# A change to a kernel

A Trainium2 kernel in raw Bass. Each change is traced through the code before it is run; then its result is given, and at the end why.

## The inputs

From the reference program:

~~~python
kernel_name = 'mk_adj_resnorm_d4_adj_r2_6e0825'
~~~

The reference program's inputs, by name, type and shape:

~~~text
x: float32 [8, 1024, 64]
adj: float32 [1024, 1024]
L0_gnn_H: float32 [1024, 64]
L0_gnn_W: float32 [64, 64]
L0_gnn_W_ind: float32 [64, 64]
L0_gnn_a_node: float32 [64]
L0_gnn_a_gn: float32 [64]
L0_gnn_a_ge: float32 [64]
L0_gnn_fcW: float32 [64, 128]
L0_gnn_fcb: float32 [128]
L0_gnn_av: float32 [128]
L1_gnn_Wh: float32 [8, 64, 128]
L1_gnn_bh: float32 [8, 128]
L1_gnn_W_out: float32 [1024, 64]
L1_gnn_b_out: float32 [64]
L2_gnn_intervention_value: float32 [1, 64]
L2_gnn_W1: float32 [64, 128]
L2_gnn_b1: float32 [64]
L2_gnn_W2: float32 [64, 64]
L2_gnn_b2: float32 [64]
L3_gnn_W: float32 [64, 64]
L3_gnn_a: float32 [128]
~~~

## The kernel

This version passes the check below. Parts that the changes do not touch are left out, as marked.

~~~python
from contextlib import ExitStack
import numpy as np
import concourse.bass as bass
from concourse import mybir
F32 = mybir.dt.float32
F16 = mybir.dt.float16
BF16 = mybir.dt.bfloat16
I32 = mybir.dt.int32
ACT = mybir.ActivationFunctionType
ALU = mybir.AluOpType
AX = mybir.AxisListType
P = 128
B, N, D = 8, 1024, 64
NT = N // P
HEADS, HID = 8, 128
E = 64
HALF = 512
NEG = -1.0e30
LOWEST = -3.0e38
SPLIT = 4096.0
# ... lines 21 to 23 left out
FREE = 1
class Mem:
    def __init__(self, nc, ctx, tag=""):
        self.nc, self.ctx, self.tag, self.sems = nc, ctx, tag, []
    def sb(self, name, shape, dt=F32):
        return self.ctx.enter_context(self.nc.sbuf_tensor(self.tag + name, shape, dt))
    def ps(self, name, shape, dt=F32):
        return self.ctx.enter_context(self.nc.psum_tensor(self.tag + name, shape, dt))
    def sem(self, name):
        if not self.sems:
            self.ctx.callback(self.clear)
        self.sems.append(self.nc.alloc_semaphore(self.tag + name))
        return self.sems[-1]
# ... lines 37 to 39 left out
def cols(i, width=P):
    return slice(i * width, (i + 1) * width)
def apart(eng, c):
    eng.sem_inc(c["passed"], 1)
def make_constants(nc, c):
    with ExitStack() as ctx:
        m = Mem(nc, ctx)
        zeroed = m.sem("ident_zeroed")
        built = c["built"]
        with nc.Block() as block:
            @block.gpsimd
            def _(pool):
                pool.memset(c["ident"][:, :], 0.0).then_inc(zeroed, 1)
# ... lines 53 to 56 left out
                pool.tensor_copy(c["ident16"][:, :], c["ident"][:, :]).then_inc(built, 1)
                pool.wait_ge(built, 2)
def load(nc, pairs, tag):
    with ExitStack() as ctx:
        loaded = Mem(nc, ctx).sem("loaded_" + tag)
        with nc.Block() as block:
            @block.sync
            def _(sp):
                for dst, src in pairs:
                    sp.dma_start(dst, src).then_inc(loaded, 16)
                sp.wait_ge(loaded, 16 * len(pairs))
def layer_norm(nc, X, tag):
    with ExitStack() as ctx:
# ... lines 70 to 74 left out
        step = m.sem("ln_step" + tag)
        centred = m.sem("ln_centred" + tag)
        squared = m.sem("ln_squared" + tag)
        var_ready = m.sem("ln_var" + tag)
        std_ready = m.sem("ln_std" + tag)
        x = X[:, :, :, :].rearrange("p t b f -> p (t b) f")
        with nc.Block() as block:
            @block.vector
            def _(dve):
                dve.tensor_reduce(out=mean[:, :], in_=x, axis=AX.X, op=ALU.add).then_inc(step, 1)
                dve.wait_ge(step, 1)
                dve.tensor_scalar(out=mean[:, :], in0=mean[:, :], scalar1=1.0 / D, scalar2=None,
                                  op0=ALU.mult).then_inc(step, 1)
                dve.wait_ge(step, 2)
                dve.tensor_tensor(out=x, in0=x, in1=mean[:, :].unsqueeze(2).broadcast_to([P, G, D]),
                                  op=ALU.subtract).then_inc(centred, 1)
                dve.wait_ge(squared, 1)
                dve.tensor_reduce(out=var[:, :], in_=sq[:, :, :], axis=AX.X, op=ALU.add).then_inc(step, 1)
                dve.wait_ge(step, 3)
                dve.tensor_scalar(out=var[:, :], in0=var[:, :], scalar1=1.0 / D, scalar2=EPS,
                                  op0=ALU.mult, op1=ALU.add).then_inc(var_ready, 1)
                dve.wait_ge(std_ready, 1)
                dve.reciprocal(var[:, :], mean[:, :]).then_inc(step, 1)
                dve.wait_ge(step, 4)
                dve.tensor_tensor(out=x, in0=x, in1=var[:, :].unsqueeze(2).broadcast_to([P, G, D]),
                                  op=ALU.mult).then_inc(step, 1)
                dve.wait_ge(step, 5)
# ... lines 102 to 107 left out
def l0_prepare(nc, w, X, st):
    LANES = 2
    with ExitStack() as ctx:
# ... lines 111 to 121 left out
        def lanes(name, shape):
            return [m.sb(f"{name}{l}", shape) for l in range(LANES)]
# ... lines 124 to 136 left out
        def each_lane(eng, steps):
            with eng.Fori(0, B // LANES) as i:
                for step in steps:
                    for l in range(LANES):
                        step(LANES * i + l, l)
        loaded = m.sem("l0_loaded")
        xb_loaded = [m.sem(f"l0_xb_loaded{l}") for l in range(LANES)]
        pro = {k: m.sem("l0_" + k) for k in ("avec", "L_ps", "masks", "avb")}
        S = {k: m.sem("l0_" + k) for k in (
# ... lines 146 to 149 left out
        with nc.Block() as block:
            @block.sync
            def _(sp):
                n = 0
                for dst, src in ((W2[:, 0:D], w["W0"]), (W2[:, D:2 * D], w["W0"]),
# ... lines 155 to 159 left out
                    sp.dma_start(dst, src).then_inc(loaded, 16)
# ... lines 161 to 168 left out
            def _(dve):
                dve.sem_inc(S["batch"], LANES)
# ... lines 171 to 173 left out
                dve.tensor_scalar(out=avec[:, 0, :], in0=ones[0:D, :], scalar1=wvec[:, 0:1], scalar2=None,
                                  op0=ALU.mult).then_inc(pro["avec"], 1)
                dve.tensor_scalar(out=avec[:, 1, :], in0=ones[0:D, :], scalar1=wvec[:, 1:2], scalar2=None,
                                  op0=ALU.mult).then_inc(pro["avec"], 1)
                dve.tensor_scalar(out=avb[:, :], in0=ones[:, :], scalar1=st["av"][:, 0:1], scalar2=None,
                                  op0=ALU.mult).then_inc(pro["avb"], 1)
                dve.tensor_scalar(out=st["av"][:, 1:2], in0=st["av"][:, 0:1], scalar1=-1.0, scalar2=None,
                                  op0=ALU.mult).then_inc(pro["avb"], 1)
                dve.tensor_scalar(out=hT_neg[:, :], in0=hT_neg[:, :], scalar1=0.0, scalar2=NEG,
                                  op0=ALU.is_le, op1=ALU.mult).then_inc(pro["masks"], 1)
                dve.tensor_scalar(out=h_neg[:, :, :], in0=h_neg[:, :, :], scalar1=0.0, scalar2=NEG,
                                  op0=ALU.is_le, op1=ALU.mult).then_inc(pro["masks"], 1)
# ... lines 186 to 189 left out
                def mask_nodes(b, l):
# ... lines 191 to 199 left out
                    dve.tensor_scalar(out=small_[l][:, 1:2], in0=small_[l][:, 0:1], scalar1=-1.0, scalar2=None,
                                      op0=ALU.mult).then_inc(S["nmax"], 1)
                def alpha(b, l):
# ... lines 203 to 205 left out
                    dve.tensor_scalar(out=al_[l][:, :], in0=al_[l][:, :], scalar1=small_[l][:, 3:4], scalar2=None,
                                      op0=ALU.mult).then_inc(S["alpha"], 1)
                def agg(b, l):
                    dve.wait_ge(S["agg_ps"], b + 1)
                    dve.tensor_copy(agT_[l][:, 0, :], psN_[l][:, HALF:HALF + E]).then_inc(S["agg"], 1)
                    dve.tensor_copy(agT_[l][:, 1, :], psN_[l][:, HALF:HALF + E]).then_inc(S["agg"], 1)
                    pairs = psN_[l][:, HALF:HALF + E].rearrange("p (j i) -> p j i", i=2)
                    dve.tensor_copy(st["aggP"][0:D, bass.ds(b, 1), :], pairs[0:D, :, 0].unsqueeze(1)).then_inc(S["agg"], 1)
                    dve.tensor_copy(st["aggP"][D:P, bass.ds(b, 1), :], pairs[D:P, :, 1].unsqueeze(1)).then_inc(S["agg"], 1)
                def edge_elu(b, l):
# ... lines 216 to 220 left out
                    dve.scalar_tensor_tensor(out=he_[l][:, :], in0=ex_[l][:, :], scalar=-1.0, in1=he_[l][:, :],
                                             op0=ALU.add, op1=ALU.min).then_inc(S["he"], 1)
                def beta(b, l):
                    dve.wait_ge(S["beta_t"], b + 1)
                    dve.tensor_scalar(out=al_[l][:, :], in0=al_[l][:, :], scalar1=SPLIT / 2, scalar2=SPLIT / 2,
                                      op0=ALU.mult, op1=ALU.add).then_inc(S["beta32"], 1)
# ... lines 227 to 231 left out
                    dve.tensor_tensor(out=bs_lo, in0=al_[l][E:P, :], in1=bs_lo, op=ALU.subtract).then_inc(S["beta"], 1)
                def coef_logits(b, l):
                    dve.wait_ge(S["se_ps"], b + 1)
                    dve.tensor_tensor(out=alT_[l][:, :, :], in0=h_neg[:, :, :],
                                      in1=psN_[l][:, 0:E].unsqueeze(1).broadcast_to([P, NT, E]),
                                      op=ALU.add).then_inc(S["c_lg"], 1)
# ... lines 238 to 241 left out
                    dve.tensor_tensor(out=alT_[l][:, :, :], in0=alT_[l][:, :, :],
                                      in1=cst_[l][:, 0, :].unsqueeze(2).broadcast_to([P, NT, E]),
                                      op=ALU.subtract).then_inc(S["c_sub"], 1)
                def coef_scale(b, l):
# ... lines 246 to 251 left out
                    dve.tensor_scalar(out=cst_[l][:, 1, :], in0=cst_[l][:, 1, :], scalar1=SPLIT, scalar2=None,
                                      op0=ALU.mult).then_inc(S["c_inv2"], 1)
                    dve.wait_ge(S["c_inv2"], b + 1)
                    twice = lg_[l][:, :].rearrange("p (t k e) -> p t k e", k=2, e=E)
                    for k in range(2):
                        dve.tensor_tensor(out=twice[:, :, k, :], in0=alT_[l][:, :, :],
                                          in1=cst_[l][:, 1, :].unsqueeze(2).broadcast_to([P, NT, E]),
                                          op=ALU.mult).then_inc(S["c_ready"], 1)
                def coef_low(b, l):
                    dve.wait_ge(S["cT_hi"], b + 1)
                    cs_lo = st["CS"][E:P, bass.ds(b, 1), :].squeeze(1)
                    dve.tensor_tensor(out=cs_lo, in0=psN_[l][E:P, :], in1=cs_lo, op=ALU.subtract).then_inc(S["batch"], 1)
                each_lane(dve, [mask_nodes, alpha, agg, edge_elu, beta, coef_logits, coef_scale, coef_low])
            @block.scalar
            def _(act):
                def copy_ht(b, l):
                    act.wait_ge(S["projected"], b + 1)
                    act.activation(lg_[l][:, :], psN_[l][:, :], ACT.Copy, scale=0.2).then_inc(S["slope"], 1)
# ... lines 270 to 286 left out
                def edge_tanh(b, l):
                    act.wait_ge(S["edge_ps"], b + 1)
                    act.activation(small_[l][:, 4:5], psN_[l][:, 0:1], ACT.Copy, scale=0.5).then_inc(S["q"], 1)
                    act.activation(Tse_[l][:, :], psN_[l][:, E:2 * E], ACT.Tanh, bias=st["fcb"][:, 0:1])\
                        .then_inc(S["Tse"], 1)
                def beta(b, l):
                    act.wait_ge(S["q"], b + 1)
                    act.wait_ge(S["projected_g"], b + 1 + LANES)
# ... lines 295 to 299 left out
                def coef_high(b, l):
                    act.wait_ge(S["cT_ps"], b + 1)
                    act.activation(st["CS"][:, bass.ds(b, 1), :].squeeze(1), psN_[l][:, :], ACT.Copy).then_inc(S["cT_hi"], 1)
                each_lane(act, [copy_ht, copy_h, alpha, copy_alpha, edge_exp, edge_tanh, beta, coef_exp, coef_high])
            @block.tensor
            def _(pe):
                pe.sem_inc(S["projected_g"], LANES)
                ident = st["ident"]
# ... lines 308 to 345 left out
                def edge(b, l):
                    pe.wait_ge(S["he"], b + 1)
                    pe.matmul(psN_[l][:, 0:1], agT_[l][0:D, :, :], wvec[:, 2:3], start=True, stop=True)
                    pe.matmul(psN_[l][:, E:2 * E], st["fcW"][:, :], he_[l][0:D, :], start=True, stop=True)\
# ... lines 350 to 353 left out
                def coefs(b, l):
                    pe.wait_ge(S["c_ready"], 2 * b + 2)
                    for t in range(NT):
                        last = pe.transpose(psN_[l][:, cols(t)], lg_[l][:, cols(t)], ident[:, :])
                    last.then_inc(S["cT_ps"], 1)
                each_lane(pe, [project_ht, project_h, project_gate, alpha, agg, edge, edge_score, coefs])
def l0_industry(nc, w, st, adjT, IND):
    with ExitStack() as ctx:
# ... lines 362 to 368 left out
        psY = [m.ps(f"psY{i}", [P, NT, D]) for i in range(2)]
        psI = [m.ps(f"psI{i}", [P, B, D]) for i in range(2)]
        loaded, adj_loaded = m.sem("ind_loaded"), [m.sem("adjrow_loaded0"), m.sem("adjrow_loaded1")]
        adjT_loaded = m.sem("adjT_loaded")
        y_ps, y_ready, ind_ps, ind_ready = (m.sem("ind_" + k) for k in ("y_ps", "y", "ps", "ready"))
        deg_part, deg_ready = m.sem("deg_part"), m.sem("deg_ready")
        with nc.Block() as block:
# ... lines 376 to 385 left out
            def _(dve):
                for t in range(NT):
                    dve.wait_ge(adj_loaded[t % 2], 16 * (t // 2 + 1))
                    dve.tensor_scalar(out=st["neg"][:, t, :], in0=adj[:, t % 2, :], scalar1=0.0, scalar2=NEG,
                                      op0=ALU.is_equal, op1=ALU.mult).then_inc(deg_part, 1)
                    dve.tensor_reduce(out=deg[:, t:t + 1], in_=adj[:, t % 2, :], axis=AX.X, op=ALU.add)\
# ... lines 392 to 416 left out
            def _(act):
                for b in range(B):
                    act.wait_ge(y_ps, b + 1)
                    act.activation(Y[:, :, b, :], psY[b % 2][:, :, :], ACT.Copy).then_inc(y_ready, 1)
                act.wait_ge(deg_ready, 1)
                for t in range(NT):
                    act.wait_ge(ind_ps, t + 1)
                    act.activation(IND[:, t, :, :], psI[t % 2][:, :, :], ACT.Copy, scale=rdeg[:, t:t + 1])\
                        .then_inc(ind_ready, 1)
def l0_edges(nc, st, gT):
# ... lines 427 to 429 left out
    with ExitStack() as ctx:
# ... lines 431 to 437 left out
        psB = [m.ps(f"psB{i}", [P, N]) for i in range(2)]
        psC = m.ps("psCe", [P, N])
        psA = m.ps("psA", [D, N])
        sel = m.sem("sel_step")
        S = {k: m.sem("edge_" + k) for k in ("beta", "coef", "c_copied", "v", "exp", "relu", "elu", "y_even", "y_odd",
# ... lines 443 to 458 left out
        def phases(eng, step):
            def batch(b, first=False, last=False):
                for k in range(RING):
                    step(b, 0, k, k if first else RING)
                with eng.Fori(1, G - 1) as g:
                    for k in range(RING):
                        step(b, g, k, RING)
                for k in range(RING):
                    step(b, G - 1, k, RING, last=last)
            batch(0, first=True)
            with eng.Fori(1, B - 1) as b:
                batch(b)
            batch(B - 1, last=True)
        with nc.Block() as block:
            @block.gpsimd
            def _(pool):
# ... lines 475 to 483 left out
                def weigh(g, k, first=False):
                    pool.wait_ge(S["elu"], RING * g + k + 1)
                    pool.wait_ge(S["c_copied"], RING // 2 * g + k // 2 + 1)
                    if not first:
                        pool.wait_ge(S["summed"], RING * (g - 1) + k + 1)
                    pool.tensor_tensor(out=y[:, k, :], in0=ex[:, k, :], in1=cc[:, :], op=ALU.mult)\
                        .then_inc(S["y_odd"], 1)
                weigh(0, 1, True)
                weigh(0, 3, True)
                with pool.Fori(1, B * G) as g:
                    weigh(g, 1)
                    weigh(g, 3)
            @block.tensor
            def _(pe):
                pe.wait_ge(sel, 6)
                def gates(b, g, k):
                    b, j, _ = place(b, g, k)
                    for hf in range(2):
                        last = pe.matmul(psB[k % 2][:, cols(hf, HALF)], SEL[:, bass.ds(2 * j, 2), :],
                                         st["BS"][:, b, cols(hf, HALF)], start=True, stop=True)
                    last.then_inc(S["beta"], 1)
                def coefs(b, g, k):
                    b, j, _ = place(b, g, k)
                    for hf in range(2):
                        last = pe.matmul(psC[:, cols(hf, HALF)], SEL[:, bass.ds(2 * j, 2), :],
                                         st["CS"][:, b, cols(hf, HALF)], start=True, stop=True)
                    last.then_inc(S["coef"], 1)
                def add_up(b, g, k):
# ... lines 512 to 517 left out
                    for hf in range(2):
                        last = pe.matmul(psA[:, cols(hf, HALF)], SUM[:, :], y[:, k % RING, cols(hf, HALF)],
                                         start=first, stop=final)
                    last.then_inc(S["summed"], 1)
                def step(b, g, k, s, last=False):
                    if not (last and k >= 1):
                        pe.wait_ge(S["v"], count(b, g, k + 1))
                        gates(b, g, k + 3)
                    if k % 2:
                        pe.wait_ge(S["y_even"], halves(b, g, k - 1))
                    elif s > 1:
                        pe.wait_ge(S["c_copied"], halves(b, g, k - 1))
                    coefs(b, g, k)
                    if s >= 3:
                        if isinstance(g, int) and g == 0 and k == 3 and s == RING:
                            pe.wait_ge(S["g"], b)
                        add_up(b, g, k - 3)
# ... lines 535 to 538 left out
                phases(pe, step)
# ... lines 540 to 542 left out
            def _(dve):
                def gate(b, g, k):
                    dve.wait_ge(S["beta"], count(b, g, k))
                    b, j, _ = place(b, g, k)
                    dve.scalar_tensor_tensor(out=v[:, k % RING, :], in0=st["hT"][:, b, :],
                                             scalar=st["aggP"][:, b, bass.ds(j, 1)], in1=psB[k % 2][:, :],
                                             op0=ALU.subtract, op1=ALU.mult).then_inc(S["v"], 1)
                def elu(b, g, k):
                    dve.wait_ge(S["relu"], count(b, g, k))
                    dve.scalar_tensor_tensor(out=ex[:, k, :], in0=ex[:, k, :], scalar=-1.0, in1=v[:, k, :],
                                             op0=ALU.add, op1=ALU.min).then_inc(S["elu"], 1)
                def weigh(b, g, k, s):
                    dve.wait_ge(S["elu"], count(b, g, k))
                    dve.wait_ge(S["coef"], count(b, g, k))
                    if s >= RING:
                        dve.wait_ge(S["summed"], count(b, g, k - RING))
                    dve.tensor_tensor(out=y[:, k, :], in0=ex[:, k, :], in1=psC[:, :], op=ALU.mult)\
                        .then_inc(S["y_even"], 1)
                def step(b, g, k, s, last=False):
                    if k % 2:
                        weigh(b, g, k - 1, s)
                    if not (last and k >= 2):
                        gate(b, g, k + 2)
                    elu(b, g, k)
                gate(0, 0, 0)
                gate(0, 0, 1)
                phases(dve, step)
            @block.scalar
            def _(act):
                def exps(b, g, k, early=False):
                    act.wait_ge(S["v"], count(b, g, k))
                    if not early:
                        if k % 2:
                            act.wait_ge(S["y_odd"], halves(b, g, k - RING))
                        else:
                            act.wait_ge(S["y_even"], halves(b, g, k - RING))
                    bb, j, _ = place(b, g, k)
                    agg = st["aggP"][:, bb, bass.ds(j, 1)]
                    act.activation(ex[:, k % RING, :], v[:, k % RING, :], ACT.Exp, bias=agg).then_inc(S["exp"], 1)
                    act.activation(v[:, k % RING, :], v[:, k % RING, :], ACT.Relu, bias=agg).then_inc(S["relu"], 1)
                def copy_sum(b):
                    act.wait_ge(S["summed"], J * b + J)
                    apart(act, st)
                    act.activation(gT[:, bass.ds(b, 1), :].squeeze(1), psA[:, :], ACT.Copy).then_inc(S["g"], 1)
                def step(b, g, k, s, last=False):
                    if k % 2 == 0 and s > 1:
                        act.wait_ge(S["coef"], count(b, g, k - 1))
                        if s >= RING:
                            act.wait_ge(S["y_odd"], halves(b, g, k - 3))
                        act.activation(cc[:, :], psC[:, :], ACT.Copy).then_inc(S["c_copied"], 1)
                    if not (last and k == 3):
                        exps(b, g, k + 1, early=s < 3)
                    if isinstance(g, int) and g == 0 and k == 2 and s == RING:
                        copy_sum(b - 1)
                exps(0, 0, 0, early=True)
                phases(act, step)
                act.wait_ge(S["coef"], B * J)
                act.wait_ge(S["y_odd"], B * J // 2 - 1)
# ... lines 601 to 680 stand in the diff
        IND = m.sb("IND", [P, NT, B, D])
        st = dict(c)
        with ExitStack() as inner:
            mi = Mem(nc, inner)
            adjT = mi.sb("adjT0", [P, NT, N])
            l0_industry(nc, w, st, adjT, IND)
        st["fcW"] = m.sb("fcW", [D, P])
        st["fcb"] = m.sb("fcb", [P, 1])
        st["av"] = m.sb("av", [P, 2])
        gT = m.sb("gT", [D, B, N])
        st["hT"] = m.sb("hT", [P, B, N])
        st["BS"] = m.sb("BS", [P, B, N], F16)
        st["CS"] = m.sb("CS", [P, B, N], F16)
        st["aggP"] = m.sb("aggP", [P, B, E // 2])
        l0_prepare(nc, w, X, st)
        l0_edges(nc, st, gT)
        l0_combine(nc, st, X, IND, gT)
TAB = HID + 3 + D
BIAS, SCALE_P, SCALE_N, WOUT = HID, HID + 1, HID + 2, HID + 3
def l1_prepare(nc, w, c, X, st):
    with ExitStack() as ctx:
        m = Mem(nc, ctx)
        WhT = m.sb("WhT", [P, HEADS, 2, D])
        Ms = m.sb("Ms", [P, HEADS, D])
        bh = m.sb("bh", [P, HEADS])
        top = m.sb("top", [P, 4, HEADS])
        psM = m.ps("psM", [P, HEADS, D])
        psX = [m.ps(f"psX{i}", [P, N], F16) for i in range(2)]
        loaded = m.sem("l1_loaded")
        S = {k: m.sem("l1p_" + k) for k in ("x_hi", "x_lo", "m_ps", "m_abs", "m_max", "pow2", "inv", "scale", "ms",
                                            "m_hi", "m_lo", "mask", "xt_ps", "xt_act", "xt_dve")}
        XP, M12, tab = st["XP"], st["M12"], st["tab"]
        with nc.Block() as block:
            @block.sync
            def _(sp):
                for k in range(2):
                    sp.dma_start(WhT[:, :, k, :], w["WhT"]).then_inc(loaded, 16)
                    sp.dma_start(tab[k * D:k * D + D, :, 0:HID], w["Wh"]).then_inc(loaded, 16)
                sp.dma_start(tab[:, :, WOUT:WOUT + D], w["Wout"]).then_inc(loaded, 16)
                sp.dma_start(bh[:, :], w["bh"]).then_inc(loaded, 16)
            @block.vector
            def _(dve):
                x = X[:, :, :, :].rearrange("p t b f -> p (t b) f")
                xp = XP[:, :, :, :].rearrange("p t b f -> p (t b) f")
                dve.tensor_scalar(out=xp[:, :, 0:D], in0=x, scalar1=SPLIT, scalar2=None, op0=ALU.mult)\
                    .then_inc(S["x_hi"], 1)
                dve.wait_ge(S["x_hi"], 1)
                dve.scalar_tensor_tensor(out=xp[:, :, D:2 * D], in0=x, scalar=SPLIT, in1=xp[:, :, 0:D],
                                         op0=ALU.mult, op1=ALU.subtract).then_inc(S["x_lo"], 1)
                dve.wait_ge(S["m_abs"], 1)
                dve.tensor_reduce(out=top[:, 0, :], in_=Ms[:, :, :], axis=AX.X, op=ALU.max).then_inc(S["m_abs"], 1)
                dve.wait_ge(S["m_max"], 1)
                dve.tensor_scalar(out=top[:, 1, :], in0=top[:, 1, :], scalar1=2.0 ** -100, scalar2=None, op0=ALU.max)\
                    .then_inc(S["pow2"], 1)
                dve.wait_ge(S["pow2"], 1)
# ... lines 736 to 740 left out
                dve.tensor_copy(tab[:, :, BIAS], bh[:, :]).then_inc(S["scale"], 1)
                dve.tensor_scalar(out=tab[:, :, SCALE_P], in0=top[:, 2, :], scalar1=2.0 ** -20, scalar2=None,
                                  op0=ALU.mult).then_inc(S["scale"], 1)
                dve.tensor_scalar(out=tab[:, :, SCALE_N], in0=top[:, 2, :], scalar1=-(2.0 ** -20), scalar2=None,
                                  op0=ALU.mult).then_inc(S["scale"], 1)
                dve.wait_ge(S["inv"], 1)
                dve.tensor_scalar(out=top[:, 3, :], in0=top[:, 3, :], scalar1=256.0, scalar2=None, op0=ALU.mult)\
                    .then_inc(S["inv"], 1)
                dve.wait_ge(S["inv"], 2)
                dve.tensor_tensor(out=Ms[:, :, :], in0=psM[:, :, :],
                                  in1=top[:, 3, :].unsqueeze(2).broadcast_to([P, HEADS, D]), op=ALU.mult)\
# ... lines 752 to 755 left out
                dve.tensor_tensor(out=M12[D:P, :, :], in0=Ms[D:P, :, :], in1=M12[D:P, :, :], op=ALU.subtract)\
# ... lines 757 to 783 left out
            def _(act):
                act.wait_ge(S["m_ps"], 1)
                act.activation(Ms[:, :, :], psM[:, :, :], ACT.Abs).then_inc(S["m_abs"], 1)
                for b in range(B):
                    act.wait_ge(S["xt_ps"], b + 1)
                    act.activation(st["XT1"][D:P, b, :], psX[b % 2][0:D, :], ACT.Copy).then_inc(S["xt_act"], 1)
                    act.activation(st["XT1"][0:D, b, :], psX[b % 2][0:D, :], ACT.Copy).then_inc(S["xt_act"], 1)
def l1_heads(nc, c, st):
    U = B * HEADS
    with ExitStack() as ctx:
        m = Mem(nc, ctx)
        XT1, XT2, XP, M12, H2, tab, ident = (st[k] for k in ("XT1", "XT2", "XP", "M12", "H2", "tab", "ident"))
        neg = c["neg"]
        TQ = [m.sb(f"TQ{q}", [P, TAB]) for q in range(2)]
# ... lines 798 to 804 left out
        EH = [m.sb(f"EH{k}", [P, NT, HALF], F16) for k in range(2)]
        EL = [m.sb(f"EL{k}", [P, NT, HALF], F16) for k in range(2)]
        Rs = m.sb("Rs", [P, HALF])
        OT = m.sb("OT", [P, HALF])
        yb = m.sb("yb", [P, HALF])
        yr = m.sb("yr", [P, HALF])
        psS = [m.ps(f"psS{i}", [P, N]) for i in range(2)]
        psE = [m.ps(f"psE{i}", [P, HALF]) for i in range(2)]
        psA = m.ps("psAtt", [P, HALF])
        psB = m.ps("psBank", [P, HALF])
        psB16 = psB[:, :].bitcast(F16)
        S = {k: m.sem("l1_" + k) for k in (
            "table", "g_ps", "g_hi", "g_lo", "gt_ps", "gt", "scores", "masked", "bias", "exps", "transposed", "hi", "lo",
# ... lines 818 to 820 left out
        with nc.Block() as block:
            @block.gpsimd
            def _(pool):
                def stage(u, q):
                    pool.tensor_copy(TQ[q][:, :], tab[:, u % HEADS, :]).then_inc(S["table"], 1)
                def unit(u, q, first=False, last=False):
                    if not first:
                        pool.wait_ge(S["h2_ps"], 2 * u)
                    if not last:
                        stage(u + 1, 1 - q)
                stage(0, 0)
                unit(0, 0, first=True)
                with pool.Fori(0, U // 2 - 1) as i:
# ... lines 834 to 836 left out
            def _(pe):
# ... lines 838 to 848 left out
                def scores(u, q, t):
                    b, _ = bh(u)
                    for xt, first in ((XT1, True), (XT2, False)):
                        for hf in range(2):
                            last = pe.matmul(psS[t % 2][:, cols(hf, HALF)], GT[q][:, cols(t)], xt[:, b, cols(hf, HALF)],
                                             start=first, stop=not first)
                    last.then_inc(S["scores"], 1)
                def transpose(u, t, first=False):
                    g = NT * u + t
                    pe.wait_ge(S["exps"], g + 1)
                    for k in range(2):
                        if not (first and t == 0):
                            pe.wait_ge(S["lo"], 2 * g - 1 + k)
                        for j in range(4):
                            last = pe.transpose(psE[k][:, cols(j)], Z[:, t % 4, cols(4 * k + j)], ident[:, :])
                        last.then_inc(S["transposed"], 1)
# ... lines 865 to 871 left out
                def spread_sums(i):
                    pe.wait_ge(S["rinv"], i + 1)
                    for t in range(4):
                        last = pe.matmul(psB[:, cols(t)], rinv[:, t:t + 1].broadcast_to([P, P]), ident[:, :],
# ... lines 876 to 957 left out
            def _(act):
                def exps(u, q, t):
                    act.wait_ge(S["bias"], NT * u + t + 1)
                    act.activation(Z[:, t % 4, :], Z[:, t % 4, :], ACT.Exp, bias=nb[:, t % 4:t % 4 + 1],
                                   scale=TQ[q][:, SCALE_P:SCALE_P + 1], accum_out=rs[q][:, t:t + 1])\
                        .then_inc(S["exps"], 1)
                def high(u, t, first=False):
# ... lines 965 to 968 left out
                    for k in range(2):
                        act.wait_ge(S["transposed"], 2 * g + k + 1)
                        act.activation(EH[half][:, 4 * k:4 * k + 4, cols(t % 4)],
                                       psE[k][:, :].rearrange("p (j n) -> p j n", n=P), ACT.Copy).then_inc(S["hi"], 1)
                def g_high(u):
                    act.wait_ge(S["g_ps"], u + 1)
                    act.activation(gg[:, :, 0:D], psB[:, :].rearrange("p (t f) -> p t f", f=D), ACT.Copy,
                                   scale=1.0 / SPLIT).then_inc(S["g_hi"], 1)
                def g_copy(u, q):
                    act.wait_ge(S["gt_ps"], u + 1)
                    act.activation(GT[q][:, :], psB16, ACT.Copy).then_inc(S["gt"], 1)
                def copy_sums(i):
                    act.wait_ge(S["r_ps"], i + 1)
                    act.activation(Rs[:, :], psB[:, :], ACT.Copy, scale=1.0 / SPLIT).then_inc(S["r_copied"], 1)
# ... lines 983 to 1017 left out
            def _(dve):
                def mask(u, q, t):
# ... lines 1020 to 1028 left out
                    dve.tensor_scalar(out=nb[:, t % 4:t % 4 + 1], in0=mx[:, t % 4:t % 4 + 1],
                                      scalar1=TQ[q][:, SCALE_N:SCALE_N + 1], scalar2=LN_PEAK,
                                      op0=ALU.mult, op1=ALU.add).then_inc(S["bias"], 1)
                def low(u, t):
                    g = NT * u + t
                    half = t // 4
                    for k in range(2):
                        dve.wait_ge(S["hi"], 2 * g + k + 1)
                        dve.tensor_tensor(out=EL[half][:, 4 * k:4 * k + 4, cols(t % 4)],
                                          in0=psE[k][:, :].rearrange("p (j n) -> p j n", n=P),
                                          in1=EH[half][:, 4 * k:4 * k + 4, cols(t % 4)],
                                          op=ALU.subtract).then_inc(S["lo"], 1)
# ... lines 1041 to 1048 left out
                def scale(i):
                    dve.wait_ge(S["r_copied"], i + 1)
                    dve.wait_ge(S["o_ps"], i + 1)
                    dve.tensor_tensor(out=OT[:, :], in0=psA[:, :], in1=Rs[:, :], op=ALU.mult).then_inc(S["o_scaled"], 1)
                def lrelu(i):
                    dve.wait_ge(S["y_biased"], i + 1)
                    dve.scalar_tensor_tensor(out=yr[:, :], in0=yb[:, :], scalar=0.01, in1=yb[:, :],
                                             op0=ALU.mult, op1=ALU.max).then_inc(S["y"], 1)
                def add_h2(i, u, half):
# ... lines 1058 to 1060 left out
                    dve.tensor_tensor(out=dst, in0=dst, in1=psB[:, 0:4 * D].rearrange("p (t f) -> p t f", f=D),
                                      op=ALU.add).then_inc(S["h2"], 1)
# ... lines 1063 to 1099 left out
def attention(nc, c, X, kind, src, wts):
    dot = kind == "dot"
    AHEAD = 2 if dot else 3
    with ExitStack() as ctx:
        m = Mem(nc, ctx, kind + "_")
        neg, ident = c["neg"], c["ident"]
# ... lines 1106 to 1126 left out
        S = {k: m.sem("at_" + k) for k in (
# ... lines 1128 to 1136 left out
        with nc.Block() as block:
            @block.gpsimd
            def _(pool):
                def stage(b, q):
                    pool.tensor_copy(Xb[q][:, :, :], src[:, :, b, :]).then_inc(S["staged"], 1)
                def add_x(b):
                    pool.wait_ge(S["o3"], b + 1)
                    pool.tensor_tensor(out=X[:, :, b, :], in0=X[:, :, b, :], in1=o2[:, :, :], op=ALU.add)\
                        .then_inc(S["x"], 1)
# ... lines 1146 to 1155 left out
                pool.sem_inc(S["x"], FREE)
# ... lines 1157 to 1160 left out
            def _(pe):
# ... lines 1162 to 1165 left out
                def prepare_x(b, q, half, first=False):
                    if half == 0:
                        pe.wait_ge(S["staged"], b + 1)
# ... lines 1169 to 1254 left out
            def _(act):
                def copy_t(b, q, half):
                    act.wait_ge(S["t_ps"], 2 * b + half + 1)
                    act.activation(Tb[q][:, cols(half, HALF)], psV[0:D, :], ACT.Copy).then_inc(S["t"], 1)
# ... lines 1259 to 1262 left out
                def exps(b, q, t, early=False):
                    g = NT * b + t
                    r = t % 4
                    act.wait_ge(S["bias"], g + 1)
# ... lines 1267 to 1308 left out
            def _(dve):
# ... lines 1310 to 1314 left out
                def mask(b, q, t):
# ... lines 1316 to 1325 left out
                    if dot:
                        dve.wait_ge(S["masked"], g + 1)
                        dve.tensor_scalar(out=nb[:, t % 4, 0:1], in0=mx[:, r], scalar1=-1.0, scalar2=None, op0=ALU.mult)\
                            .then_inc(S["bias"], 1)
                def bias_1(b, q, t):
# ... lines 1331 to 1336 left out
                    dve.tensor_scalar(out=na[:, r], in0=mx[:, r], scalar1=e1[q][:, t, 0:1], scalar2=-1.0,
                                      op0=ALU.add, op1=ALU.mult).then_inc(S["na"], 1)
                def bias_2(b, q, t):
                    r = slice(t % 4, t % 4 + 1)
                    dve.wait_ge(S["na"], NT * b + t + 1)
                    dve.scalar_tensor_tensor(out=nm[:, r], in0=na[:, r], scalar=0.2, in1=na[:, r],
                                             op0=ALU.mult, op1=ALU.min).then_inc(S["nm"], 1)
                def bias_3(b, q, t):
                    dve.wait_ge(S["nm"], NT * b + t + 1)
                    dve.tensor_scalar(out=nb[:, t % 4, :], in0=e1[q][:, t, :], scalar1=nm[:, t % 4:t % 4 + 1],
                                      scalar2=None, op0=ALU.add).then_inc(S["bias"], 1)
# ... lines 1348 to 1361 left out
                def finish(b):
# ... lines 1363 to 1367 left out
                    else:
                        dve.wait_ge(S["oexp"], b + 1)
                        dve.tensor_scalar(out=oe[:, :, :], in0=oe[:, :, :], scalar1=1.0, scalar2=-1.0, op0=ALU.min,
                                          op1=ALU.add).then_inc(S["o2"], 1)
                    dve.wait_ge(S["o2"], b + 1)
                    dve.wait_ge(S["x"], b + FREE)
                    apart(dve, c)
                    if dot:
                        dve.scalar_tensor_tensor(out=o2[:, :, :], in0=oe[:, :, :], scalar=0.01, in1=oe[:, :, :],
                                                 op0=ALU.mult, op1=ALU.max).then_inc(S["o3"], 1)
                    else:
                        dve.scalar_tensor_tensor(out=o2[:, :, :], in0=o[:, :, :], scalar=0.0, in1=oe[:, :, :],
                                                 op0=ALU.max, op1=ALU.add).then_inc(S["o3"], 1)
# ... lines 1381 to 1423 left out
def layer1(nc, w, c, X):
    with ExitStack() as ctx:
# ... lines 1426 to 1428 left out
        with ExitStack() as inner:
            mi = Mem(nc, inner)
            st = dict(c, H2=H2, XT1=mi.sb("XT1", [P, B, N], F16), XT2=mi.sb("XT2", [P, B, N], F16),
                      XP=mi.sb("XP", [P, NT, B, 2 * D], F16), M12=mi.sb("M12", [P, HEADS, D], F16),
# ... lines 1433 to 1437 left out
def layer2(nc, w, c, X):
    STEPS, PAIRS = 3, B // 2
    with ExitStack() as ctx:
# ... lines 1441 to 1449 left out
        psE, psH, psT, psN = (m.ps(k, [P, N]) for k in ("psE2", "psH2", "psT2", "psN2"))
        zeroed, copied, loaded = m.sem("l2_zeroed"), m.sem("l2_copied"), m.sem("l2_loaded")
        adj_loaded = m.sem("l2_adj_loaded")
        S = {k: m.sem("l2_" + k) for k in ("vt0_ps", "vt0", "eff_ps", "eff", "h_ps", "h", "v_ps", "vt", "v")}
        with nc.Block() as block:
# ... lines 1455 to 1459 left out
            def _(sp):
# ... lines 1461 to 1464 left out
                for k in range(2):
                    blk = slice(k * D, k * D + D)
                    for dst, src in ((W1a[blk, blk], w["W1T"][0:D, :]), (W1b[blk, blk], w["W1T"][D:2 * D, :]),
                                     (W2[blk, blk], w["W2T"]), (b1[blk, :], w["b1"]), (b2[blk, :], w["b2"]),
                                     (b2r[:, k, :], w["b2row"].partition_broadcast(P))):
                        sp.dma_start(dst, src).then_inc(loaded, 16)
# ... lines 1471 to 1476 left out
            def _(dve):
                dve.sem_inc(S["v"], FREE)
                dve.tensor_copy(V[:, :, :, :], X[:, :, :, :]).then_inc(copied, 1)
                dve.wait_ge(loaded, 16 * 20)
                for p in range(PAIRS):
                    dve.wait_ge(S["vt0_ps"], p + 1)
                    dve.tensor_copy(VT[:, p, :], (psE, psH, psT, psN)[p][:, :]).then_inc(S["vt0"], 1)
                with dve.Fori(0, STEPS) as s:
                    for p in range(PAIRS):
                        i = PAIRS * s + p
                        dve.wait_ge(S["v_ps"], i + 1 + FREE)
                        dve.tensor_scalar(out=VT[:, p, :], in0=psT[:, :], scalar1=b2[:, 0:1], scalar2=None, op0=ALU.add)\
                            .then_inc(S["vt"], 1)
                        dve.tensor_tensor(out=V[:, :, 2 * p:2 * p + 2, :].rearrange("p t b f -> p t (b f)"),
                                          in0=psN[:, :].rearrange("p (t c) -> p t c", c=P),
                                          in1=b2r[:, :, :].rearrange("p b f -> p (b f)").unsqueeze(1)
                                          .broadcast_to([P, NT, P]), op=ALU.add).then_inc(S["v"], 1)
                dve.wait_ge(S["v"], STEPS * PAIRS + FREE)
                dve.tensor_tensor(out=X[:, :, :, :].rearrange("p t b f -> p (t b f)"),
                                  in0=X[:, :, :, :].rearrange("p t b f -> p (t b f)"),
                                  in1=V[:, :, :, :].rearrange("p t b f -> p (t b f)"), op=ALU.add).then_inc(copied, 1)
            @block.tensor
            def _(pe):
                pe.sem_inc(S["v_ps"], FREE)
# ... lines 1501 to 1508 left out
                def effects(s, p):
                    i = PAIRS * s + p
                    pe.wait_ge(S["eff"], i + FREE)
# ... lines 1512 to 1517 left out
                def update(s, p):
                    i = PAIRS * s + p
                    pe.wait_ge(S["eff"], i + 1 + FREE)
# ... lines 1521 to 1524 left out
                def output(s, p):
                    i = PAIRS * s + p
                    pe.wait_ge(S["h"], i + 1)
                    pe.wait_ge(S["v"], i + FREE)
# ... lines 1529 to 1533 left out
                with pe.Fori(0, STEPS) as s:
                    pe.wait_ge(S["v"], PAIRS * s + FREE)
# ... lines 1536 to 1542 left out
            def _(act):
                act.sem_inc(S["eff"], FREE)
                with act.Fori(0, STEPS) as s:
                    for p in range(PAIRS):
                        i = PAIRS * s + p
                        act.wait_ge(S["eff_ps"], i + 1)
                        act.activation(EF[:, :], psE[:, :], ACT.Copy).then_inc(S["eff"], 1)
                        act.wait_ge(S["h_ps"], i + 1)
                        act.wait_ge(S["v_ps"], i + FREE)
                        act.activation(HT[:, :], psH[:, :], ACT.Relu, bias=b1[:, 0:1]).then_inc(S["h"], 1)
def layer3(nc, w, c, X):
    with ExitStack() as ctx:
# ... lines 1555 to 1559 left out
        with ExitStack() as inner:
            mi = Mem(nc, inner)
            psA = mi.ps("psA3", [D, 2, P])
            loaded, ones, rep, a_ps, done = (mi.sem("l3_" + k) for k in ("loaded", "ones", "rep", "a_ps", "a"))
            with nc.Block() as block:
                @block.sync
                def _(sp):
                    for dst, src in ((W3T[:, :], w["W3T"]), (W3[:, :], w["W3"]), (a3[:, :], w["a3"])):
                        sp.dma_start(dst, src).then_inc(loaded, 16)
                @block.vector
                def _(dve):
# ... lines 1571 to 1573 left out
                    for k in range(2):
                        dve.tensor_scalar(out=a3b[:, k, :], in0=a3b[:, k, :], scalar1=a3[:, k:k + 1], scalar2=None,
                                          op0=ALU.mult).then_inc(rep, 1)
# ... lines 1577 to 1587 left out
def build(nc, w, out, layers=(0, 1, 2, 3)):
    with ExitStack() as ctx:
        m = Mem(nc, ctx)
        X = m.sb("X", [P, NT, B, D])
        c = {"ident": m.sb("ident", [P, P]), "ident16": m.sb("ident16", [P, P], F16),
             "built": m.sem("ident_built"), "passed": m.sem("passed"),
# ... lines 1594 to 1602 left out
        stored = m.sem("stored")
        with nc.Block() as block:
            @block.sync
            def _(sp):
                sp.dma_start(out, X[:, :, :, :]).then_inc(stored, 16)
# ... lines 1608 to 1645 left out
~~~

## The check

Each version is built for the chip and then run in the instruction-level simulator with its race detector on. The run must end, and the outputs must be finite and agree with the reference within bounds. A version can fail by a data race, a semaphore race, a deadlock, NaN or inf, wrong values, a read of memory that it has not written, or a refusal by the build. The simulator fills memory that was never written with NaN and refuses most reads of bytes that still belong to an earlier tile.

## Change 1, to the kernel above

~~~diff
--- before.py
+++ after.py
@@ -601,80 +601,112 @@
                 act.activation(cc[:, :], psC[:, :], ACT.Copy).then_inc(S["c_copied"], 1)
                 copy_sum(B - 1)
 def l0_combine(nc, st, X, IND, gT):
+    LANES = 2
     with ExitStack() as ctx:
         m = Mem(nc, ctx)
-        indb = m.sb("indb", [P, NT, D])
-        gb = m.sb("gb", [D, N])
-        indT = m.sb("indT", [D, N])
-        T1 = m.sb("T1", [P, N])
-        T2 = m.sb("T2", [P, N])
-        gN = m.sb("gN", [P, NT, D])
-        d = m.sb("dmix", [P, NT, D])
-        wt = m.sb("wt", [P, NT])
-        psT = m.ps("psT0", [D, N])
-        psGn = m.ps("psGn", [P, NT, D])
-        psF = [m.ps(f"psF{i}", [P, N]) for i in range(2)]
-        psD = m.ps("psD", [P, NT])
-        S = {k: m.sem("comb_" + k) for k in ("staged", "tr", "indT", "fc", "tanh", "diff", "w", "w1", "gN", "d", "d2", "d3", "x")}
+        def lanes(name, shape):
+            return [m.sb(f"{name}{l}", shape) for l in range(LANES)]
+        indb = lanes("indb", [P, NT, D])
+        gb = lanes("gb", [D, N])
+        indT = lanes("indT", [D, N])
+        T1 = lanes("T1", [P, N])
+        T2 = lanes("T2", [P, N])
+        gN = lanes("gN", [P, NT, D])
+        d = lanes("dmix", [P, NT, D])
+        wt = lanes("wt", [P, NT])
+        psF = [m.ps(f"psF{l}", [P, N]) for l in range(LANES)]
+        psGn = [m.ps(f"psGn{l}", [P, NT, D]) for l in range(LANES)]
+        psD = m.ps("psD", [P, LANES, NT])
+        S = {k: m.sem("comb_" + k) for k in ("staged", "tr", "indT", "fc1", "fc2", "tanh1", "tanh2", "diff", "w", "w1",
+                                             "gN", "d", "d2", "d3", "x")}
+        def each_lane(eng, steps):
+            with eng.Fori(0, B // LANES) as i:
+                for step in steps:
+                    for l in range(LANES):
+                        step(LANES * i + l, l)
         with nc.Block() as block:
             @block.gpsimd
             def _(pool):
-                with pool.Fori(0, B) as b:
-                    pool.wait_ge(S["x"], b + FREE)
-                    pool.tensor_copy(indb[:, :, :], IND[:, :, b, :]).then_inc(S["staged"], 1)
-                    pool.tensor_copy(gb[:, :], gT[:, b, :]).then_inc(S["staged"], 1)
+                def stage(b, l):
+                    pool.wait_ge(S["d3"], b + 1)
+                    pool.tensor_copy(indb[l][:, :, :], IND[:, :, b, :]).then_inc(S["staged"], 1)
+                    pool.tensor_copy(gb[l][:, :], gT[:, b, :]).then_inc(S["staged"], 1)
+                each_lane(pool, [stage])
             @block.tensor
             def _(pe):
-                with pe.Fori(0, B) as b:
+                def fc(l, src):
+                    for hf in range(2):
+                        last = pe.matmul(psF[l][:, cols(hf, HALF)], st["fcW"][:, :], src[:, cols(hf, HALF)],
+                                         start=True, stop=True)
+                    return last
+                def turn(b, l):
                     pe.wait_ge(S["staged"], 2 * b + 2)
+                    pe.wait_ge(S["tanh2"], b + 1)
                     apart(pe, st)
                     for t in range(NT):
-                        pe.transpose(psT[:, cols(t)], indb[:, t, :], st["ident"][:, :])
-                        last = pe.transpose(psGn[:, t, :], gb[:, cols(t)], st["ident"][0:D, 0:D])
+                        pe.transpose(psF[l][0:D, cols(t)], indb[l][:, t, :], st["ident"][:, :])
+                        last = pe.transpose(psGn[l][:, t, :], gb[l][:, cols(t)], st["ident"][0:D, 0:D])
                     last.then_inc(S["tr"], 1)
-                    for hf in range(2):
-                        pe.matmul(psF[1][:, cols(hf, HALF)], st["fcW"][:, :], gb[:, cols(hf, HALF)],
-                                  start=True, stop=True)
+                def fc_industry(b, l):
                     pe.wait_ge(S["indT"], b + 1)
-                    for hf in range(2):
-                        last = pe.matmul(psF[0][:, cols(hf, HALF)], st["fcW"][:, :], indT[:, cols(hf, HALF)],
-                                         start=True, stop=True)
-                    last.then_inc(S["fc"], 1)
-                    pe.wait_ge(S["tanh"], 2 * b + 2)
-                    for t in range(NT):
-                        pe.matmul(psD[:, t:t + 1], T1[:, cols(t)], st["av"][:, 0:1], start=True, stop=False)
-                        last = pe.matmul(psD[:, t:t + 1], T2[:, cols(t)], st["av"][:, 1:2], start=False, stop=True)
+                    fc(l, indT[l]).then_inc(S["fc1"], 1)
+                def fc_g(b, l):
+                    pe.wait_ge(S["tanh1"], b + 1)
+                    fc(l, gb[l]).then_inc(S["fc2"], 1)
+                def difference(b, l):
+                    pe.wait_ge(S["tanh2"], b + 1 + LANES)
+                    pe.wait_ge(S["w"], b + 1)
+                    for t in range(NT):
+                        pe.matmul(psD[:, l, t:t + 1], T1[l][:, cols(t)], st["av"][:, 0:1], start=True, stop=False)
+                        last = pe.matmul(psD[:, l, t:t + 1], T2[l][:, cols(t)], st["av"][:, 1:2],
+                                         start=False, stop=True)
                     last.then_inc(S["diff"], 1)
+                each_lane(pe, [turn, fc_industry, fc_g, difference])
             @block.scalar
             def _(act):
-                with act.Fori(0, B) as b:
+                act.sem_inc(S["tanh2"], LANES)
+                act.sem_inc(S["w"], LANES)
+                def copy_industry(b, l):
                     act.wait_ge(S["tr"], b + 1)
-                    act.activation(indT[:, :], psT[:, :], ACT.Copy).then_inc(S["indT"], 1)
-                    act.wait_ge(S["fc"], b + 1)
-                    act.activation(T1[:, :], psF[0][:, :], ACT.Tanh, bias=st["fcb"][:, 0:1]).then_inc(S["tanh"], 1)
-                    act.activation(T2[:, :], psF[1][:, :], ACT.Tanh, bias=st["fcb"][:, 0:1]).then_inc(S["tanh"], 1)
+                    act.activation(indT[l][:, :], psF[l][0:D, :], ACT.Copy).then_inc(S["indT"], 1)
+                def tanh_industry(b, l):
+                    act.wait_ge(S["fc1"], b + 1)
+                    act.activation(T1[l][:, :], psF[l][:, :], ACT.Tanh, bias=st["fcb"][:, 0:1]).then_inc(S["tanh1"], 1)
+                def tanh_g(b, l):
+                    act.wait_ge(S["fc2"], b + 1)
+                    act.activation(T2[l][:, :], psF[l][:, :], ACT.Tanh, bias=st["fcb"][:, 0:1]).then_inc(S["tanh2"], 1)
+                def weight(b, l):
                     act.wait_ge(S["diff"], b + 1)
-                    act.activation(wt[:, :], psD[:, :], ACT.Tanh, scale=0.5).then_inc(S["w"], 1)
+                    act.activation(wt[l][:, :], psD[:, l, :], ACT.Tanh, scale=0.5).then_inc(S["w"], 1)
+                each_lane(act, [copy_industry, tanh_industry, tanh_g, weight])
             @block.vector
             def _(dve):
-                dve.sem_inc(S["x"], FREE)
-                with dve.Fori(0, B) as b:
+                dve.sem_inc(S["d3"], LANES)
+                def copy_g(b, l):
                     dve.wait_ge(S["tr"], b + 1)
-                    dve.tensor_copy(gN[:, :, :], psGn[:, :, :]).then_inc(S["gN"], 1)
+                    dve.tensor_copy(gN[l][:, :, :], psGn[l][:, :, :]).then_inc(S["gN"], 1)
+                def subtract(b, l):
                     dve.wait_ge(S["gN"], b + 1)
-                    dve.tensor_tensor(out=d[:, :, :], in0=indb[:, :, :], in1=gN[:, :, :], op=ALU.subtract)\
+                    dve.tensor_tensor(out=d[l][:, :, :], in0=indb[l][:, :, :], in1=gN[l][:, :, :], op=ALU.subtract)\
                         .then_inc(S["d"], 1)
-                    dve.wait_ge(S["w"], b + 1)
-                    dve.tensor_scalar(out=wt[:, :], in0=wt[:, :], scalar1=0.5, scalar2=0.5, op0=ALU.mult, op1=ALU.add)\
-                        .then_inc(S["w1"], 1)
+                def to_sigmoid(b, l):
+                    dve.wait_ge(S["w"], b + 1 + LANES)
+                    dve.tensor_scalar(out=wt[l][:, :], in0=wt[l][:, :], scalar1=0.5, scalar2=0.5, op0=ALU.mult,
+                                      op1=ALU.add).then_inc(S["w1"], 1)
+                def weigh(b, l):
                     dve.wait_ge(S["w1"], b + 1)
-                    dve.tensor_tensor(out=d[:, :, :], in0=d[:, :, :], in1=wt[:, :].unsqueeze(2).broadcast_to([P, NT, D]),
+                    dve.tensor_tensor(out=d[l][:, :, :], in0=d[l][:, :, :],
+                                      in1=wt[l][:, :].unsqueeze(2).broadcast_to([P, NT, D]),
                                       op=ALU.mult).then_inc(S["d2"], 1)
+                def add_g(b, l):
                     dve.wait_ge(S["d2"], b + 1)
-                    dve.tensor_tensor(out=d[:, :, :], in0=d[:, :, :], in1=gN[:, :, :], op=ALU.add).then_inc(S["d3"], 1)
-                    dve.wait_ge(S["d3"], b + 1)
-                    dve.tensor_tensor(out=X[:, :, b, :], in0=X[:, :, b, :], in1=d[:, :, :], op=ALU.add)\
+                    dve.tensor_tensor(out=d[l][:, :, :], in0=d[l][:, :, :], in1=gN[l][:, :, :], op=ALU.add)\
+                        .then_inc(S["d3"], 1)
+                def add_x(b, l):
+                    dve.wait_ge(S["d3"], b + 1 + LANES)
+                    dve.tensor_tensor(out=X[:, :, b, :], in0=X[:, :, b, :], in1=d[l][:, :, :], op=ALU.add)\
                         .then_inc(S["x"], 1)
+                each_lane(dve, [copy_g, subtract, to_sigmoid, weigh, add_g, add_x])
 def layer0(nc, w, c, X):
     with ExitStack() as ctx:
         m = Mem(nc, ctx)
~~~

### Trace

1. The single hunk rewrites `l0_combine` into two lanes, `b = 2*i + l`, `i = 0..3`.
- SBUF: `indb, gb, indT, T1, T2, gN, d, wt` become one tile per lane.
- PSUM: `psT` is removed and the industry transposes go to `psF[l][0:D]`. `psGn` is per lane. `psD` becomes one tensor `[P, LANES, NT]` with a slice per lane.
- Semaphores: `fc` and `tanh` split into `fc1, fc2, tanh1, tanh2`. `tanh2`, `w` and `d3` are preloaded with 2.
- Pool: `stage` waits on `d3` instead of `x`.
- PE: `turn, fc_industry, fc_g, difference`.
- ACT: `copy_industry, tanh_industry, tanh_g, weight`.
- DVE: `copy_g, subtract, to_sigmoid, weigh, add_g, add_x`.

2. PSUM space. `psF[l]` is 1024 fp32 = 4096 bytes, 2 banks each, 4 banks in all. `psGn[l]` is 8*64*4 = 2048 bytes, one bank each, 2 in all. `psD` is 2*8*4 = 64 bytes, one bank. The total is 7 of 8 banks. Lane 0's slice of `psD` (bytes 0..31) and lane 1's (bytes 32..63) lie in that same bank on all 128 partitions.

3. SBUF space per partition, fp32. One lane: `indb` 2048, `gb` 4096, `indT` 4096, `T1` 4096, `T2` 4096, `gN` 2048, `d` 2048, `wt` 32, together 22560 bytes; two lanes 45120. Live around it: `X` 16 KiB, `IND` 16, `gT` 32, `hT` 32, `BS` 16, `CS` 16, `aggP` 1, `neg` of `[P, NT, N]` at most 32, identities under 1. That is about 163 KiB plus 44 KiB, about 207 KiB if `neg` is fp32. In bytes: 16384+16384+32768+32768+16384+16384+1024+32768+512+256+512+4+8 = 166156, plus 45120 = 211276, against about 212,800 for about 208 KiB. It fits by about 1,500 bytes on those terms. The dtype of `neg` and any further tensors are in lines left out, so the total is not fully formed.

4. Semaphore counts and liveness. In trip 0, `stage(0,0)` and `stage(1,1)` need `d3 >= 1, 2`, met by the preload of 2. `turn` needs `staged >= 2, 4` and `tanh2 >= 1, 2`. `difference(0)` needs `tanh2 >= 3` (`tanh_g(0)`) and `w >= 1`; `difference(1)` needs `tanh2 >= 4` and `w >= 2`. `to_sigmoid(0)` needs `w >= 3`, given by `weight(0)`. `add_x(0)` needs `d3 >= 3`, given by `add_g(0)`. In trip 1, `stage(2)` needs `d3 >= 3`. In the last trip, b = 7 needs `tanh2 >= 10`, `w >= 10`, `d3 >= 10`, each equal to 2 plus 8 increments. Every semaphore has one incrementing engine, and every wait points to an earlier step or trip, so no cycle forms.

5. Reuse of `psF[l]`. Does the `fc` matmul overwrite the transposes before ACT copies them? `fc_industry` has `pe.wait_ge(S["indT"], b + 1)`, raised by that copy. `fc_g` waits `tanh1 >= b+1`, so `tanh_industry` has finished reading. The next `turn(b+2)` waits `tanh2 >= b+3`, which is `tanh_g(b)`. All three overwrites are ordered, and each matmul has `start=True` into one bank of 512 columns.

6. `psGn[l]`, `gN`, `indb`, `gb`. `turn(b+2)` waits on `staged`, whose copies wait on `d3 >= b+3`, raised by `add_g(b)`. That follows `weigh(b)`, `to_sigmoid(b)`, `weight(b)`, `difference(b)` and `tanh_g(b)` by waits, so PE's reads of `gb[l]` and `indb[l]` are complete, and `copy_g(b)` is complete through the `gN` wait. `subtract(b)` reads `indb[l]` before `weigh(b)` on the DVE queue, linked as in the old order. DVE reads bank `psGn[0]` while PE writes `psGn[1]`, a different bank.

7. `T1, T2, indT, wt`. `tanh_industry(b+2)` waits `fc1`, a matmul issued after `difference(b)`; matmuls complete in program order per the Trainium skill, PSUM — Partial Sum Buffer. `weight(b+2)` overwrites `wt[l]` after the chain `diff`, `staged`, `d3`, which lies past `weigh(b)`. These close.

8. `d[l]` across trips. `add_x(b)` reads `d[l]`, and `subtract(b+2)` writes it. The old pool wait on `x` ordered this; now no wait names `x`. `subtract(b+2)` waits `gN >= b+3`, raised on completion of `copy_g(b+2)`, a DVE instruction behind `add_x(b)` in a strict FIFO queue. That gives an order through the same queue, so this is at most a possible report. It would come in trip 1.

9. `psD` across lanes. PE issues, in trip 0:
`difference(0,0)`: 16 matmuls into `psD[:, 0, t:t+1]`, `last.then_inc(S["diff"], 1)`;
`difference(1,1)`: `pe.wait_ge(S["tanh2"], 4)`, `pe.wait_ge(S["w"], 2)`, then 16 matmuls into `psD[:, 1, t:t+1]`.
ACT runs `tanh_g(0)`, `tanh_g(1)`, then `weight(0,0)`: `act.wait_ge(S["diff"], 1)` and a read of `psD[:, 0, :]`.
Is that ACT read ordered against lane 1's matmuls? `w >= 2` is already met by `act.sem_inc(S["w"], LANES)`, so PE does not wait for `weight(0)`, which raises `w` to 3. `tanh2 >= 4` comes from `tanh_g(1)`, the instruction directly before `weight(0)`. Both `weight(0)` and `difference(1)` are therefore released by the same two events: the end of `difference(0)` and the end of `tanh_g(1)`. No edge joins them.

10. The consequence. The Trainium skill, PSUM — Partial Sum Buffer, states that a TensorE write and a ScalarE read in one bank and quadrant collide even at disjoint columns, and that guarding must go by bank. Step 2 put both lane slices in one bank on all four quadrants. The wait `w >= b+1` protects only the same lane's slice from two batches back: at b = 3 it asks `w >= 4`, `weight(1)`, while `weight(2)` reads the bank concurrently. The conflict recurs at b = 1, 3, 5, 7. In the old code `psD` had one writer and one reader in strict alternation, through `diff` and the `w` to `x` to `staged` chain. That `apart(pe, st)` exists for PSUM hand-overs does not help here: it stands in `turn` only and waits on nothing.

11. The other direction: `difference(2,0)` against `weight(1,1)`. It waits `tanh2 >= 5`, raised by `tanh_g(2)`, which ACT runs after `weight(1)`. That side is ordered. The written-bits are also safe: each column's `start=True` and `start=False` pair completes before the next `start=True` clears the bank's bits, and the data remain.

12. Weighing. The build fits in PSUM, and in SBUF on the printed terms with a narrow margin. Semaphore counts are consistent and no hang appears. The missing order between `weight(0,0)` reading `psD[:, 0, :]` and `difference(1,1)` writing `psD[:, 1, :]` in the same bank is present on every schedule, in trip 0, ahead of the weaker `d[l]` question of step 8. The forecast is a data race reported as a PSUM bank conflict on `psD`.

Verdict before the run: it fails with a data race (chance of passing: 17 in 100).

### Result

The version failed with a data race.

~~~text
PsumBankConflict: PSUM bank conflict (core 0): Activation READ(psD) and the earlier PE WRITE(psD) both use PSUM bank 6, partitions 0-31, and nothing orders them: the earlier instruction is PE instruction #2059 and engine Activation is only synchronized with PE instructions through #2050.
Prior Instruction I-2703 :  PE Matmult out=[dt.float32@psD_set+12:[[16, 128], [1, 1]]] in=[dt.float32@av_set:[[2, 128], [1, 1]], dt.float32@T11_set+512:[[1024, 128], [1, 128]]] start_tensor_calc=True stop_tensor_calc=False tile_size=(128, 128) tile_position=(0, 0) 
Current Instruction I-2741 : ACT Activation wait:S[comb_diff]>=R[Activation_tmp_2724] out=[dt.float32@wt0_set:[[8, 128], [1, 8]]] in=[dt.float32@psD_set:[[16, 128], [1, 8]], 0, 0.5, 0] func=ActivationFunctionType.Tanh  update:S[comb_w]++1
~~~

## Trying a fix

Steps 9 and 10 found this fault. The PE write at `psD_set+12` is lane 1, column 4; the Activation read covers lane 0, both in bank 6, unordered. The repair must give each lane its own bank; a wait instead would hold one lane for the other.

~~~diff
--- before.py
+++ after.py
@@ -617,5 +617,5 @@
         psF = [m.ps(f"psF{l}", [P, N]) for l in range(LANES)]
         psGn = [m.ps(f"psGn{l}", [P, NT, D]) for l in range(LANES)]
-        psD = m.ps("psD", [P, LANES, NT])
+        psD = m.ps("psD", [P, LANES, HALF])
         S = {k: m.sem("comb_" + k) for k in ("staged", "tr", "indT", "fc1", "fc2", "tanh1", "tanh2", "diff", "w", "w1",
                                              "gN", "d", "d2", "d3", "x")}
@@ -678,5 +678,5 @@
                 def weight(b, l):
                     act.wait_ge(S["diff"], b + 1)
-                    act.activation(wt[l][:, :], psD[:, l, :], ACT.Tanh, scale=0.5).then_inc(S["w"], 1)
+                    act.activation(wt[l][:, :], psD[:, l, 0:NT], ACT.Tanh, scale=0.5).then_inc(S["w"], 1)
                 each_lane(act, [copy_industry, tanh_industry, tanh_g, weight])
             @block.vector
~~~

With `HALF` fp32 words per lane, the slices of `psD` are 2048 bytes apart, in banks 6 and 7. Reuse within a lane is held by `w >= b + 1`. PSUM becomes 4 + 2 + 2 = 8 banks, as many as the old `l0_combine` took, so it should fit. The remaining risk is `d[l]` from step 8, ordered by the `gN` wait on a later DVE instruction. A pass is likely. Chance of passing: 88 in 100.

The patched version passed the check.

The run confirms that a whole bank of `psD` per lane removes the conflict, and `d[l]` drew no report; the patched version was not run on a chip. The patch cures the fault and keeps both lanes' overlap, at the price of the eighth PSUM bank. The word "must" before the patch is too strict: `w >= b + 2` in `difference`, which was not run, would order it behind the other lane's last `weight` inside one bank, giving up the overlap of those two steps.

## Why change 1 failed

The rule comes from the Trainium skill, PSUM — Partial Sum Buffer: accesses of two engines must be ordered by bank and quadrant, even at disjoint columns. Before the change, the chain from `w` through `x` to `staged` kept the next `psD` matmuls behind the read. A chip would be harmed where the accesses overlap: that page reports `PSUM_COLLISION`, status 1004 and wrong reads (not run).

The trace in hindsight. The forecast was right. Steps 9 and 10 decided it, on the shared bank of step 2. One statement in step 9 is loose: "released by the same two events". `weight(0)` waits only on `diff >= 1`; `difference(1)` waits on `tanh2 >= 4` and `w >= 2`; the rest is queue order. Step 3 rested on left-out lines for `neg`; the build succeeded, so the space fits. Step 10's "exists for PSUM hand-overs" is a guess: the code shows only a `sem_inc` of `passed`. The numbers in the message, #2059 and #2050, fit step 12's "in trip 0".

To carry over. When a change splits a loop into lanes and gives each lane a slice of one small PSUM tensor, check whether the slices share a bank and quadrant. If they do, every access by one engine to one lane's slice, read or write, must be ordered against another engine's accesses to the other lane's slice. A wait for the same lane's last use guards the slice, while the PSUM rule goes by bank and quadrant.
